# A change to a kernel

A Trainium2 kernel in Tile. Each change is traced through the code before it is run; then its result is given, and at the end why.

## The reference

~~~python
import numpy as np
import jax
import jax.numpy as jnp
def _softmax(x, axis=-1):
    return jax.nn.softmax(x, axis=axis)
def _gelu(x):
    return jax.nn.gelu(x, approximate=True)
def _silu(x):
    return jax.nn.silu(x)
def _sigmoid(x):
    return jax.nn.sigmoid(x)
def _layernorm(x, axis=-1, eps=1e-05):
    m = jnp.mean(x, axis=axis, keepdims=True)
    v = jnp.var(x, axis=axis, keepdims=True)
    return (x - m) / jnp.sqrt(v + eps)
def _scatter_add(tgt, idx, src, axis=0):
    return tgt.at[idx].add(src)
def _segment_sum(src, seg, n):
    return jax.ops.segment_sum(src, seg, n)
kernel_name = 'mk_adaln_ffn_d1_seqx_r4_e85548'
def setup_inputs(seed: int=0):
    np.random.seed(seed)
    _w = jnp.asarray
    def _rec_inputs():
        import jax
        import jax.numpy as jnp
        _rk = jax.random.key(seed)
        x = 7.971e-05 + 1 * jax.random.normal(jax.random.fold_in(_rk, 1), (16, 256, 256), jnp.float32)
        _lenS = 256 - jax.random.randint(jax.random.fold_in(_rk, 7), (16,), 0, max(1, 256 // 4) + 1, jnp.int32)
        _lenS2 = 256 - jax.random.randint(jax.random.fold_in(_rk, 8), (16,), 0, max(1, 256 // 4) + 1, jnp.int32)
        itok_B_0_6 = jax.random.randint(jax.random.fold_in(_rk, 11), (16,), 0, 7, jnp.int32)
        return (x, itok_B_0_6)
    x, itok_B_0_6 = _rec_inputs()
    def _L0_cond_setup():
        import jax, jax.numpy as jnp
        import numpy as np
        N_PROFILES = 8
        HIDDEN = 256
        BOTTLENECK = 128
        EPS = 1e-05
        key = jax.random.key(seed)
        ks = jax.random.split(key, 8)
        B, S, H, K, P = (16, 512, HIDDEN, BOTTLENECK, N_PROFILES)
        down_w = jax.random.normal(ks[0], (P, H, K), dtype=jnp.float32) * (1.0 / np.sqrt(H))
        down_b = jax.random.normal(ks[1], (P, K), dtype=jnp.float32) * 0.01
        up_w = jax.random.normal(ks[2], (P, K, H), dtype=jnp.float32) * (1.0 / np.sqrt(K))
        up_b = jax.random.normal(ks[3], (P, H), dtype=jnp.float32) * 0.01
        ln_g = jnp.ones((P, H), dtype=jnp.float32)
        ln_b = jnp.zeros((P, H), dtype=jnp.float32)
        hidden = jax.random.normal(ks[4], (B, S, H), dtype=jnp.float32)
        profile_ids = jax.random.randint(ks[5], (B,), 0, P)
        return {'hidden': hidden, 'profile_ids': profile_ids, 'down_w': down_w, 'down_b': down_b, 'up_w': up_w, 'up_b': up_b, 'ln_g': ln_g, 'ln_b': ln_b}
    _L0_cond_all = _L0_cond_setup()
    _L0_cond_in = {k: v for k, v in _L0_cond_all.items() if k in ('down_w', 'down_b', 'up_w', 'up_b', 'ln_g', 'ln_b')}
    del _L0_cond_all
    def _L0_ffn_setup():
        import jax, jax.numpy as jnp
        import numpy as np
        TOP_K = 2
        def _mlp(x, w1, b1, w2, b2):
            h = jax.nn.gelu(jnp.einsum('bsd,di->bsi', x, w1) + b1)
            return jnp.einsum('bsi,id->bsd', h, w2) + b2
        key = jax.random.key(seed)
        ks = jax.random.split(key, 8)
        B, S, D, I, E = (2, 512, 256, 1024, 8)
        s_in = 1.0 / np.sqrt(D)
        s_mid = 1.0 / np.sqrt(I)
        return {'x': jax.random.normal(ks[0], (B, S, D), jnp.float32), 'gate_w': jax.random.normal(ks[1], (D, E), jnp.float32) * s_in, 'gate_b': jnp.zeros((E,), jnp.float32), 'sh_w1': jax.random.normal(ks[2], (D, I), jnp.float32) * s_in, 'sh_b1': jnp.zeros((I,), jnp.float32), 'sh_w2': jax.random.normal(ks[3], (I, D), jnp.float32) * s_mid, 'sh_b2': jnp.zeros((D,), jnp.float32), 'ew1': jax.random.normal(ks[4], (E, D, I), jnp.float32) * s_in, 'eb1': jnp.zeros((E, I), jnp.float32), 'ew2': jax.random.normal(ks[5], (E, I, D), jnp.float32) * s_mid, 'eb2': jnp.zeros((E, D), jnp.float32)}
    _L0_ffn_all = _L0_ffn_setup()
    _L0_ffn_in = {k: v for k, v in _L0_ffn_all.items() if k in ('gate_w', 'gate_b', 'sh_w1', 'sh_b1', 'sh_w2', 'sh_b2', 'ew1', 'eb1', 'ew2', 'eb2')}
    del _L0_ffn_all
    return {'x': x, 'itok_B_0_6': itok_B_0_6, 'L0_cond_down_w': _L0_cond_in['down_w'], 'L0_cond_down_b': _L0_cond_in['down_b'], 'L0_cond_up_w': _L0_cond_in['up_w'], 'L0_cond_up_b': _L0_cond_in['up_b'], 'L0_cond_ln_g': _L0_cond_in['ln_g'], 'L0_cond_ln_b': _L0_cond_in['ln_b'], 'L0_ffn_gate_w': _L0_ffn_in['gate_w'], 'L0_ffn_gate_b': _L0_ffn_in['gate_b'], 'L0_ffn_sh_w1': _L0_ffn_in['sh_w1'], 'L0_ffn_sh_b1': _L0_ffn_in['sh_b1'], 'L0_ffn_sh_w2': _L0_ffn_in['sh_w2'], 'L0_ffn_sh_b2': _L0_ffn_in['sh_b2'], 'L0_ffn_ew1': _L0_ffn_in['ew1'], 'L0_ffn_eb1': _L0_ffn_in['eb1'], 'L0_ffn_ew2': _L0_ffn_in['ew2'], 'L0_ffn_eb2': _L0_ffn_in['eb2']}
def reference(x, itok_B_0_6, L0_cond_down_w, L0_cond_down_b, L0_cond_up_w, L0_cond_up_b, L0_cond_ln_g, L0_cond_ln_b, L0_ffn_gate_w, L0_ffn_gate_b, L0_ffn_sh_w1, L0_ffn_sh_b1, L0_ffn_sh_w2, L0_ffn_sh_b2, L0_ffn_ew1, L0_ffn_eb1, L0_ffn_ew2, L0_ffn_eb2):
    import jax
    import jax.numpy as jnp
    def _L0_cond_ref(hidden, profile_ids, down_w, down_b, up_w, up_b, ln_g, ln_b):
        import jax, jax.numpy as jnp
        import numpy as np
        N_PROFILES = 8
        HIDDEN = 256
        BOTTLENECK = 128
        EPS = 1e-05
        Wd = down_w[profile_ids]
        bd = down_b[profile_ids][:, None]
        Wu = up_w[profile_ids]
        bu = up_b[profile_ids][:, None]
        g = ln_g[profile_ids][:, None]
        b = ln_b[profile_ids][:, None]
        z = jax.nn.relu(jnp.einsum('bsh,bhk->bsk', hidden, Wd) + bd)
        y = hidden + jnp.einsum('bsk,bkh->bsh', z, Wu) + bu
        mu = jnp.mean(y, axis=-1, keepdims=True)
        var = jnp.mean(jnp.square(y - mu), axis=-1, keepdims=True)
        return (y - mu) * jax.lax.rsqrt(var + EPS) * g + b
    def _L0_ffn_ref(x, gate_w, gate_b, sh_w1, sh_b1, sh_w2, sh_b2, ew1, eb1, ew2, eb2):
        import jax, jax.numpy as jnp
        import numpy as np
        TOP_K = 2
        def _mlp(x, w1, b1, w2, b2):
            h = jax.nn.gelu(jnp.einsum('bsd,di->bsi', x, w1) + b1)
            return jnp.einsum('bsi,id->bsd', h, w2) + b2
        E = ew1.shape[0]
        router_probs = jax.nn.softmax(jnp.einsum('bsd,de->bse', x, gate_w) + gate_b, axis=-1)
        expert_values, expert_indices = jax.lax.top_k(router_probs, k=TOP_K)
        expert_values = expert_values / (jnp.sum(expert_values, axis=-1, keepdims=True) + 1e-09)
        h = jax.nn.gelu(jnp.einsum('bsd,edi->bsei', x, ew1) + eb1)
        all_outputs = jnp.einsum('bsei,eid->bsed', h, ew2) + eb2
        one_hot = jax.nn.one_hot(expert_indices, E, dtype=x.dtype)
        weights_E = (one_hot * expert_values[..., None]).sum(axis=2)
        moe_out = jnp.einsum('bse,bsed->bsd', weights_E, all_outputs)
        return x + _mlp(x, sh_w1, sh_b1, sh_w2, sh_b2) + moe_out
    x = x + _L0_ffn_ref(_L0_cond_ref(x, itok_B_0_6, L0_cond_down_w, L0_cond_down_b, L0_cond_up_w, L0_cond_up_b, L0_cond_ln_g, L0_cond_ln_b), L0_ffn_gate_w, L0_ffn_gate_b, L0_ffn_sh_w1, L0_ffn_sh_b1, L0_ffn_sh_w2, L0_ffn_sh_b2, L0_ffn_ew1, L0_ffn_eb1, L0_ffn_ew2, L0_ffn_eb2)
    return x
_drawn_inputs = setup_inputs
def setup_inputs(seed=0):
    import zlib
    import numpy as np
    out = dict(_drawn_inputs(seed))
    spreads = {'L0_cond_ln_g': (1.0, 0.2),
     'L0_cond_ln_b': (0.0, 0.1),
     'L0_ffn_gate_b': (0.0, 0.1),
     'L0_ffn_sh_b1': (0.0, 0.1),
     'L0_ffn_sh_b2': (0.0, 0.1),
     'L0_ffn_eb1': (0.0, 0.339),
     'L0_ffn_eb2': (0.0, 0.1)}
    factors = {'L0_cond_down_b': 3.595, 'L0_cond_up_b': 3.505}
    for name, (base, spread) in spreads.items():
        noise = np.random.default_rng([zlib.crc32(name.encode()), seed]).standard_normal(out[name].shape)
        drawn = base * np.exp(spread * noise) if base else spread * noise
        out[name] = jnp.asarray(drawn.astype(out[name].dtype))
    for name, factor in factors.items():
        out[name] = (out[name] * factor).astype(out[name].dtype)
    return out
~~~

## The kernel

This version passes the check below.

~~~python
from contextlib import ExitStack
import concourse.bass as bass
import concourse.tile as tile
from concourse import mybir
from concourse.bass import ds
from concourse.masks import make_identity
from concourse._compat import with_exitstack
F32 = mybir.dt.float32
F16 = mybir.dt.float16
BF16 = mybir.dt.bfloat16
I32 = mybir.dt.int32
AF = mybir.ActivationFunctionType
ALU = mybir.AluOpType
AX = mybir.AxisListType
PSUM = bass.MemoryType.PSUM
DRAM = bass.MemoryType.DRAM
P = 128
NB = 16
S = 256
D = 256
FF = 1024
E = 8
NT = NB * S
NTILE = NT // P
NC = FF // P
KC = D // P
BLK = 256
NBLK = (2 * NT + E * (BLK - 1)) // BLK
NDYN = NBLK - E
NV = E * NT + NDYN * BLK
NBUF = 3
GRPS = (4, 4, 4, 4, 4, 4, 4, 4)
G0 = tuple(sum(GRPS[:g]) for g in range(len(GRPS) + 1))
TG = 1024
P0_AT = 5
RATIO = 1.3
N_ACT = 8
N_TAB = 4
N_AHEAD = 24
ALT = (3, 5, 7)
MANUAL = ('SP',)
SCAT = 2
MID = ()
O_W1 = 0
O_W2 = 2 * KC * FF
WCOLS = O_W2 + 2 * NC * D
TAILF = 11 + D
EXP_MASK = 0x7F800000
S_BITS = float((127 + 14 + 127) << 23)
R_BITS = float(14 << 23)
LN_EPS = 1e-5
RSQRT_SEED = float(0x5F3759DF)
@with_exitstack
def adapter_moe_kernel(
    ctx: ExitStack,
    tc: tile.TileContext,
    x: bass.AP,
    xT: bass.AP,
    ids: bass.AP,
    adp: bass.AP,
    rows: bass.AP,
    lngb: bass.AP,
    gate_w: bass.AP,
    gate_b: bass.AP,
    ew: bass.AP,
    eb2: bass.AP,
    sb2: bass.AP,
    out: bass.AP,
):
    nc = tc.nc
    keep = ctx.enter_context(tc.tile_pool(name="keep", bufs=1))
    hp = ctx.enter_context(tc.tile_pool(name="hp", bufs=2))
    dp = ctx.enter_context(tc.tile_pool(name="dp", bufs=1, space=DRAM))
    ps_a = ctx.enter_context(tc.tile_pool(name="ps_a", bufs=3, space=PSUM))
    ps_y = ctx.enter_context(tc.tile_pool(name="ps_y", bufs=2, space=PSUM))
    ps_t = ctx.enter_context(tc.tile_pool(name="ps_t", bufs=3, space=PSUM))
    scr = dp.tile([E, P, WCOLS], F16, tag="scr", name="scr")
    scrt = dp.tile([E, P, TAILF], F32, tag="scrt", name="scrt")
    xrow = dp.tile([NT, 2 * D], F16, tag="xrow", name="xrow")
    idx = dp.tile([NV, 1], I32, tag="idx", name="idx")
    yrow = dp.tile([2 * NT + NV, D], F32, tag="yrow", name="yrow")
    def const(shape, dt, name):
        return keep.tile(shape, dt, tag=name, name=name)
    base = const([P, NTILE, D], F32, "base")
    xlnT = const([P, NB, 2, KC, S], F16, "xlnT")
    wsh = const([P, WCOLS], F16, "wsh")
    tsh = const([P, 11], F32, "tsh")
    L = const([P, NTILE, E], F32, "L")
    oh = const([P, 2, NTILE, E], F32, "oh")
    m1 = const([P, NTILE], F32, "m1")
    sli = const([P, 2, NTILE], I32, "sli")
    tst = [const([P, TAILF], F32, f"tst{i}") for i in range(NBUF)]
    ident = const([P, P], F16, "ident")
    make_identity(nc, ident)
    def pow2_scales(m, s_bits, r_bits):
        n = m.shape[1]
        e = hp.tile([P, n], I32, tag=f"p2e{n}", name=f"p2e{n}")
        nc.vector.tensor_scalar(m, m, 1e-18, None, ALU.max)
        nc.vector.tensor_scalar(e, m.bitcast(I32), EXP_MASK, None, ALU.bitwise_and)
        nc.vector.tensor_scalar(s_bits.bitcast(I32), e, -1.0, S_BITS, ALU.mult, ALU.add)
        nc.vector.tensor_scalar(r_bits.bitcast(I32), e, R_BITS, None, ALU.subtract)
    def allmax(dst, src):
        nc.gpsimd.partition_all_reduce(dst, src, P, bass.bass_isa.ReduceOp.max)
    ids_sb = const([1, NB], I32, "ids_sb")
    gw32 = const([P, KC, E], F32, "gw32")
    gb_t = const([P, 32], F32, "gb_t")
    sb2_b = const([P, D], F32, "sb2_b")
    gateb_b = const([P, E], F32, "gateb_b")
    amx0 = const([P, 3], F32, "amx0")
    amx = const([P, 3], F32, "amx")
    hbound = const([P, 1], F32, "hbound")
    mx = const([P, 2], F32, "mx")
    sx = const([P, 2], F32, "sx")
    rx = const([P, 2], F32, "rx")
    rlog = const([P, 1], F32, "rlog")
    gw = const([P, 2, KC, E], F16, "gw")
    def x_scales():
        nc.vector.tensor_reduce(amx0[:, 0:1], gb_t[:, 0:16], AX.X, ALU.max, apply_absolute_value=True)
        nc.vector.tensor_reduce(amx0[:, 1:2], gb_t[:, 16:32], AX.X, ALU.max, apply_absolute_value=True)
        nc.vector.tensor_reduce(amx0[:, 2:3], gw32, AX.XY, ALU.max, apply_absolute_value=True)
        allmax(amx, amx0)
        nc.vector.tensor_tensor(hbound, amx[:, 0:1], amx[:, 1:2], ALU.add)
        nc.vector.tensor_scalar(hbound, hbound, 256.0, None, ALU.mult)
        nc.vector.tensor_scalar(mx[:, 0:1], amx[:, 0:1], 16.0, amx[:, 1:2], ALU.mult, ALU.add)
        nc.vector.tensor_copy(mx[:, 1:2], amx[:, 2:3])
        pow2_scales(mx, sx, rx)
        nc.vector.tensor_tensor(rlog, rx[:, 0:1], rx[:, 1:2], ALU.mult)
        nc.vector.tensor_scalar(gw[:, 0], gw32, sx[:, 1:2], None, ALU.mult)
        nc.vector.scalar_tensor_tensor(
            gw[:, 1], gw32, sx[:, 1:2], gw[:, 0], ALU.mult, ALU.subtract
        )
    pooled = []
    def anchor(ins):
        pooled[:] = [getattr(ins, "ins", ins)]
    def rsqrt(pool, r, var, n):
        V = nc.vector
        t = pool.tile([P, n], F32, tag=f"rs_t{n}", name="rs_t")
        a = pool.tile([P, n], F32, tag=f"rs_a{n}", name="rs_a")
        V.tensor_scalar(a, var, LN_EPS, None, ALU.add)
        yield
        V.tensor_scalar(
            r.bitcast(I32), a.bitcast(I32), -0.5, RSQRT_SEED, ALU.mult, ALU.add
        )
        yield
        for _ in range(3):
            V.scalar_tensor_tensor(t, r, -0.5, r, ALU.mult, ALU.mult)
            yield
            V.tensor_tensor(t, t, a, ALU.mult)
            yield
            V.scalar_tensor_tensor(r, t, 1.5, r, ALU.add, ALU.mult)
            yield
    half = const([P, 2], F32, "half")
    nc.gpsimd.memset(half, 0.5)
    warm = const([P, 2], F32, "warm")
    def mlp_steps(xin, w, tail, evac, act_hi=False):
        hh = hp.tile([P, 2, NC, BLK], F16, tag="hh", name="hh")
        w1 = w[:, O_W1 : O_W1 + 2 * KC * FF].rearrange("p (l k f) -> p l k f", l=2, k=KC)
        w2 = w[:, O_W2 : O_W2 + 2 * NC * D].rearrange("p (l c d) -> p l c d", l=2, c=NC)
        st = {}
        def g1(c):
            if c % 4 == 0:
                st["h"] = hp.tile([P, 4, BLK], F32, tag="h32", name="h32")
            h32 = st["h"]
            pa = ps_a.tile([P, BLK], F32, tag="pa", name="pa")
            seq = [(wl, xl, k) for k in range(KC) for wl, xl in ((0, 0), (0, 1), (1, 0))]
            for i, (wl, xl, k) in enumerate(seq):
                nc.tensor.matmul(
                    pa,
                    w1[:, wl, k, c * P : (c + 1) * P],
                    xin[:, xl, k, :],
                    start=i == 0,
                    stop=i == len(seq) - 1,
                )
            nc.scalar.activation(
                h32[:, c % 4, :],
                pa,
                AF.Gelu_apprx_tanh,
                bias=tail[:, c : c + 1],
                scale=tail[:, 8:9],
            )
            if c % 4 == 3:
                hi = hh[:, 0, c - 3 : c + 1, :]
                if act_hi:
                    nc.scalar.activation(hi, h32, AF.Copy, scale=tail[:, 9:10])
                else:
                    nc.vector.tensor_scalar(hi, h32, tail[:, 9:10], None, ALU.mult)
                later.append(
                    lambda: nc.vector.scalar_tensor_tensor(
                        hh[:, 1, c - 3 : c + 1, :], h32, tail[:, 9:10], hi,
                        ALU.mult, ALU.subtract,
                    )
                )
        def g2(c):
            if c == 0:
                st["py"] = ps_y.tile([P, 2, D], F32, tag="py", name="py")
            py = st["py"]
            t = c // 4
            seq = [
                (hl, wl, k)
                for k in range((c % 4) * 2, (c % 4) * 2 + 2)
                for hl, wl in ((0, 0), (0, 1), (1, 0))
            ]
            for i, (hl, wl, k) in enumerate(seq):
                mm = nc.tensor.matmul(
                    py[:, t, :],
                    hh[:, hl, k, t * P : (t + 1) * P],
                    w2[:, wl, k, :],
                    start=c % 4 == 0 and i == 0,
                    stop=c % 4 == 3 and i == len(seq) - 1,
                )
                last_mm[:] = [getattr(mm, "ins", mm)]
            if c == 7:
                later.append(lambda: evac(py))
        return g1, g2
    pend = []
    last_mm = []
    later = []
    def settle(n):
        for f in later[:n]:
            f()
        del later[:n]
    def unit_steps(unit):
        g1, g2 = unit
        prev = pend.pop() if pend else None
        pend.append(g2)
        for c in range(NC):
            n = len(later)
            g1(c)
            settle(n)
            yield
            if prev is not None:
                n = len(later)
                prev(c)
                settle(n)
                if c == NC - 1:
                    settle(9)
                yield
    def run_unit(unit):
        for _ in unit_steps(unit):
            pass
    def flush():
        g2 = pend.pop()
        settle(9)
        for c in range(NC):
            g2(c)
        settle(9)
    def shared_unit(b, act_hi=False):
        def evac(py):
            dst = base[:, 2 * b : 2 * b + 2, :]
            nc.vector.scalar_tensor_tensor(dst, py, tsh[:, 10:11], dst, ALU.mult, ALU.add)
        return mlp_steps(xlnT[:, b], wsh, tsh, evac, act_hi)
    wst = []
    junk = [xlnT[:, NB - 2 : NB].rearrange("p b l k s -> p (b l k s)")]
    def alloc_wst(pool):
        i = len(wst)
        wst.append(pool.tile([P, WCOLS], F16, tag=f"wst{i}", name=f"wst{i}", bufs=1))
    def prep_half(e, h):
        n = 2056 - 8 * h
        if e in ALT:
            o = 2 * 1024 + h * 2 * 2056
            t = xlnT.rearrange("p b l k s -> p (b l k s)")[:, o : o + 2 * n].bitcast(F32)
        else:
            t = wp.tile([P, 2056], F32, tag="wf", name="wf", bufs=2)
        nc.sync.dma_start(t[:, 0:n], ew[e, :, h * 2056 : h * 2056 + n])
        return t
    def prep_load(e):
        return [prep_half(e, h) for h in range(2)]
    class Prep:
        def __init__(self, e, wf):
            self.e, self.wf = e, wf
            self.m0 = wp.tile([P, 3], F32, tag="m0", name="m0")
            self.m = wp.tile([P, 3], F32, tag="m", name="m")
            self.sc = wp.tile([P, 3], F32, tag="sc", name="sc")
            self.rc = wp.tile([P, 3], F32, tag="rc", name="rc")
            self.tl = wp.tile([P, 11], F32, tag="tl", name="tl")
        def square(self, h):
            o = 2 * h
            nc.scalar.activation(
                junk[0], self.wf[h][:, 0:2048], AF.Square, accum_out=self.m0[:, o : o + 1]
            )
        def bmax(self):
            nc.vector.tensor_reduce(
                self.m0[:, 1:2], self.wf[0][:, 2048:2056], AX.X, ALU.max,
                apply_absolute_value=True,
            )
        def root(self, h):
            m0, o = self.m0, 2 * h
            nc.gpsimd.tensor_tensor(m0[:, o : o + 1], m0[:, o : o + 1], half[:, 0:1], ALU.pow)
        def reduce(self, lo, hi):
            allmax(self.m[:, lo:hi], self.m0[:, lo:hi])
        def hscale(self):
            m = self.m
            nc.vector.tensor_scalar(m[:, 1:2], m[:, 0:1], hbound, m[:, 1:2], ALU.mult, ALU.add)
        def scales(self, lo, hi):
            pow2_scales(self.m[:, lo:hi], self.sc[:, lo:hi], self.rc[:, lo:hi])
        def tail1(self, tl):
            nc.vector.tensor_copy(tl[:, 0:8], self.wf[0][:, 2048:2056])
            nc.vector.tensor_tensor(tl[:, 8:9], rx[:, 0:1], self.rc[:, 0:1], ALU.mult)
            nc.vector.tensor_copy(tl[:, 9:10], self.sc[:, 1:2])
        def tail2(self, tl):
            rc = self.rc
            nc.vector.tensor_tensor(tl[:, 10:11], rc[:, 1:2], rc[:, 2:3], ALU.mult)
        def scale_steps(self):
            self.square(0)
            yield
            self.square(1)
            yield
            self.bmax()
            nc.gpsimd.tensor_tensor(
                self.m0[:, 0:3:2], self.m0[:, 0:3:2], half, ALU.pow
            )
            self.reduce(0, 3)
            yield
            self.hscale()
            self.scales(0, 3)
            self.tail1(self.tl)
            self.tail2(self.tl)
            yield
        def weights(self):
            return wsh if self.e == E else wst[self.e % NBUF]
        def hi(self, h):
            w, o = self.weights(), (O_W1, O_W2)[h]
            nc.scalar.activation(
                w[:, o : o + 2048], self.wf[h][:, 0:2048], AF.Copy,
                scale=self.sc[:, 2 * h : 2 * h + 1],
            )
        def lo(self, h):
            w, o = self.weights(), (O_W1, O_W2)[h]
            nc.vector.scalar_tensor_tensor(
                w[:, o + 2048 : o + 4096], self.wf[h][:, 0:2048],
                self.sc[:, 2 * h : 2 * h + 1], w[:, o : o + 2048], ALU.mult, ALU.subtract,
            )
        def split_steps(self):
            e, tail = self.e, tst[self.e % NBUF]
            nc.vector.tensor_copy(tail[:, 0:11], self.tl)
            nc.sync.dma_start(tail[:, 11 : 11 + D], eb2[e : e + 1, :].partition_broadcast(P))
            for h in range(2):
                self.hi(h)
                yield
                self.lo(h)
                yield
        def steps(self):
            yield from self.scale_steps()
            yield from self.split_steps()
    def run(steps):
        for _ in steps:
            pass
    def store_split(e):
        for o in (O_W1, O_W2):
            nc.sync.dma_start(scr[e, :, o : o + 4096], wst[e % NBUF][:, o : o + 4096])
        nc.sync.dma_start(scrt[e], tst[e % NBUF])
    def adapter_load(ap, b, early=None):
        xt = ap.tile([P, 2, D], F32, tag="xt", name="xt", bufs=6)
        nc.sync.dma_start(xt, x[b * S : (b + 1) * S, :].rearrange("(t p) d -> p t d", p=P))
        xTt = ap.tile([P, KC, S], F32, tag="xTt", name="xTt", bufs=4)
        nc.sync.dma_start(xTt, xT[b])
        if early is not None:
            early()
        pid = nc.sync.value_load(ids_sb[0:1, b : b + 1], min_val=0, max_val=7)
        wa = ap.tile([P, 513], F32, tag="wa", name="wa", bufs=4)
        nc.sync.dma_start(wa, adp[ds(pid, 1)].rearrange("o p f -> (o p) f"))
        rw = ap.tile([P, 3, D], F32, tag="rw", name="rw", bufs=6)
        nc.sync.dma_start(
            rw.rearrange("p r d -> p (r d)"), rows[ds(pid, 1), :].partition_broadcast(P)
        )
        return xt, xTt, wa, rw
    def adapter_x(ap, loaded):
        y, xTt, wa, rw = loaded
        anchor(nc.gpsimd.tensor_tensor(y, y, rw[:, 0:1, :].broadcast_to([P, 2, D]), ALU.add))
        return y, xTt, wa, rw
    def adapter_z(ap, loaded):
        y, xTt, wa, rw = loaded
        pz = ps_t.tile([P, S], F32, tag="pt", name="pz")
        for k in range(KC):
            nc.tensor.matmul(
                pz, wa[:, k * P : (k + 1) * P], xTt[:, k, :], start=k == 0, stop=k == KC - 1
            )
        zT = ap.tile([P, S], F32, tag="zT", name="zT")
        return zT, lambda: nc.scalar.activation(zT, pz, AF.Relu, bias=wa[:, 512:513])
    def adapter_up(loaded, zT):
        wa = loaded[2]
        py = ps_t.tile([P, 2, D], F32, tag="pt", name="pya")
        for t in range(2):
            nc.tensor.matmul(
                py[:, t, :], zT[:, t * P : (t + 1) * P], wa[:, 256:512], start=True, stop=True
            )
        return py
    def adapter_stats(ap, loads, pys):
        n = len(loads)
        st = ap.tile([P, 2 * n, 6], F32, tag=f"st{n}", name="st")
        mv = ap.tile([P, 2 * n, 2], F32, tag=f"mv{n}", name="mv")
        rstd = ap.tile([P, 2 * n], F32, tag=f"rstd{n}", name="rstd")
        for i in range(n):
            y = loads[i][0]
            nc.vector.tensor_tensor(y, pys[i], y, ALU.add)
            yield 600
            for t in range(2):
                nc.vector.bn_stats(st[:, 2 * i + t, :], y[:, t, :])
                yield 335
        for j in range(2 * n):
            nc.vector.bn_aggr(mv[:, j, :], st[:, j, :])
            yield
        yield from rsqrt(ap, rstd, mv[:, :, 1], 2 * n)
        for i in range(n):
            y, xTt, wa, rw = loads[i]
            yield (rw, y, mv[:, 2 * i : 2 * i + 2, :], rstd[:, 2 * i : 2 * i + 2])
    def adapter_ln(b, st):
        rw, y, mv, rstd = st
        xn = base[:, 2 * b : 2 * b + 2, :]
        for t in range(2):
            nc.vector.scalar_tensor_tensor(
                y[:, t, :], y[:, t, :], mv[:, t, 0:1], rw[:, 1, :], ALU.subtract, ALU.mult
            )
            yield 396
        for t in range(2):
            nc.vector.scalar_tensor_tensor(
                xn[:, t, :], y[:, t, :], rstd[:, t : t + 1], rw[:, 2, :], ALU.mult, ALU.add
            )
            yield 396
    def adapter_hi(ap, b):
        hl = ap.tile([P, 2, 2, D], F16, tag="hl", name="hl")
        xn = base[:, 2 * b : 2 * b + 2, :]
        nc.scalar.activation(hl[:, :, 0, :], xn, AF.Copy, scale=sx[:, 0:1])
        return hl
    def adapter_lo(b, hl):
        xn = base[:, 2 * b : 2 * b + 2, :]
        ins = nc.vector.scalar_tensor_tensor(
            hl[:, :, 1, :], xn, sx[:, 0:1], hl[:, :, 0, :], ALU.mult, ALU.subtract
        )
        nc.sync.dma_start(
            xrow[b * S : (b + 1) * S, :].rearrange("(t p) f -> p t f", p=P),
            hl.rearrange("p t l d -> p t (l d)"),
        )
        return getattr(ins, "ins", ins)
    def adapter_T(b, hl):
        pt = ps_t.tile([P, 2, KC, S], F16, tag="pt", name="ptx")
        for t in range(2):
            for l in range(2):
                for k in range(KC):
                    nc.tensor.transpose(
                        pt[:, l, k, t * P : (t + 1) * P],
                        hl[:, t, l, k * P : (k + 1) * P],
                        ident,
                    )
        return lambda: nc.scalar.activation(xlnT[:, b], pt, AF.Copy)
    def gate(b):
        pg = ps_t.tile([P, 2, E], F32, tag="pt", name="pg")
        for t in range(2):
            tok = slice(t * P, (t + 1) * P)
            seq = [(xl, wl, k) for k in range(KC) for xl, wl in ((0, 0), (0, 1), (1, 0))]
            for i, (xl, wl, k) in enumerate(seq):
                nc.tensor.matmul(
                    pg[:, t, :], xlnT[:, b, xl, k, tok], gw[:, wl, k, :],
                    start=i == 0, stop=i == len(seq) - 1,
                )
        return lambda: nc.vector.scalar_tensor_tensor(
            L[:, 2 * b : 2 * b + 2, :], pg, rlog,
            gateb_b.unsqueeze(1).broadcast_to([P, 2, E]), ALU.mult, ALU.add,
        )
    def iota_f(n, name, base=0, step=1, cm=0, dt=F32):
        ti = const([P, n], I32, name + "_i")
        nc.gpsimd.iota(ti, pattern=[[step, n]], base=base, channel_multiplier=cm)
        if dt is I32:
            return ti
        tf = const([P, n], dt, name)
        nc.vector.tensor_copy(tf, ti)
        return tf
    rev8 = iota_f(E, "rev8", base=E, step=-1)
    vbase = iota_f(E, "vbase", step=NT)
    iota128 = iota_f(P, "iota128", dt=F16)
    iota_p = iota_f(1, "iota_p", cm=1)
    tokid = iota_f(2 * NTILE, "tokid", step=P, cm=1, dt=I32)
    ltri = const([P, P], F16, "ltri")
    nc.vector.tensor_scalar(ltri, iota128, iota_p, None, ALU.is_gt)
    ones = const([P, P], F16, "ones")
    nc.vector.memset(ones, 1.0)
    mc = const([P, len(GRPS) + 1, E], F16, "mc")
    nc.vector.memset(mc[:, 0, :], 0.0)
    def route_top(rp, g):
        V = nc.vector
        j0, GRP = G0[g], GRPS[g]
        TJ = [P, GRP, E]
        js = slice(j0, j0 + GRP)
        rev_b = rev8.unsqueeze(1).broadcast_to(TJ)
        def rt(shape, dt, name):
            return rp.tile(shape, dt, tag=name, name=name)
        def first_max(src, m, o):
            i = rt([P, GRP], F32, "imax")
            t = rt(TJ, F32, "fm")
            V.tensor_reduce(m, src, AX.X, ALU.max)
            yield
            V.tensor_tensor(t, src, m.unsqueeze(2).broadcast_to(TJ), ALU.is_ge)
            yield
            V.tensor_tensor(t, t, rev_b, ALU.mult)
            yield
            V.tensor_reduce(i, t, AX.X, ALU.max)
            yield
            V.tensor_tensor(o, rev_b, i.unsqueeze(2).broadcast_to(TJ), ALU.is_equal)
            yield
        Lg = L[:, js, :]
        yield from first_max(Lg, m1[:, js], oh[:, 0, js, :])
        L2 = rt(TJ, F32, "L2")
        V.scalar_tensor_tensor(L2, oh[:, 0, js, :], -3.0e38, Lg, ALU.mult, ALU.add)
        yield
        m2 = rt([P, GRP], F32, "m2")
        yield from first_max(L2, m2, oh[:, 1, js, :])
        M = rt(TJ, F16, "M")
        V.tensor_tensor(M, oh[:, 0, js, :], oh[:, 1, js, :], ALU.add)
        yield
        ms = rt([P, E], F32, "ms")
        V.tensor_reduce(ms, M.rearrange("p j e -> p e j"), AX.X, ALU.add)
        yield
        V.tensor_tensor(mc[:, g + 1, :], mc[:, g, :], ms, ALU.add)
        yield
        yield M
    def route(rp, g):
        for v in route_top(rp, g):
            if v is not None:
                M = v
            yield None
        yield from route_slots(rp, g, M)
    def route_slots(rp, g, M):
        V = nc.vector
        j0, GRP = G0[g], GRPS[g]
        TJ = [P, GRP, E]
        js = slice(j0, j0 + GRP)
        def rt(shape, dt, name):
            return rp.tile(shape, dt, tag=name, name=name)
        pr = ps_t.tile(TJ, F32, tag="pt", name="pr")
        nc.tensor.matmul(pr, ltri, M, start=True, stop=False)
        for j in range(GRP - 1):
            n = GRP - 1 - j
            nc.tensor.matmul(
                pr[:, j + 1 :, :], ones, M[:, j : j + 1, :].broadcast_to([P, n, E]),
                start=False, stop=False,
            )
        nc.tensor.matmul(
            pr, ones, mc[:, g : g + 1, :].broadcast_to(TJ), start=False, stop=True
        )
        slot = rt(TJ, F32, "slot")
        V.tensor_tensor(slot, pr, vbase.unsqueeze(1).broadcast_to(TJ), ALU.add)
        yield
        t2 = rt([P, 2, GRP, E], F32, "t2")
        V.tensor_tensor(
            t2, oh[:, :, js, :], slot.unsqueeze(1).broadcast_to([P, 2, GRP, E]), ALU.mult
        )
        yield
        sl = rt([P, 2, GRP], F32, "sl")
        V.tensor_reduce(sl, t2, AX.X, ALU.add)
        yield
        V.tensor_copy(sli[:, :, js], sl)
        yield
        todo.extend((c, j) for j in range(j0, j0 + GRP) for c in range(2))
    todo = []
    def scatter_ids(n):
        for _ in range(min(n, len(todo))):
            c, j = todo.pop(0)
            with tc.issue_after(pooled[0]):
                ins = nc.gpsimd.indirect_dma_start(
                    out=idx[:, :],
                    out_offset=bass.IndirectOffsetOnAxis(ap=sli[:, c, j : j + 1], axis=0),
                    in_=tokid[:, c * NTILE + j : c * NTILE + j + 1],
                    in_offset=None,
                )
            apart("isc", ins)
    def apart(group, ins):
        ins = getattr(ins, "ins", ins)
        tc.declare_no_dep(ins, group=group, reason="rows of the scatters differ")
        tc.add_to_no_dep_group(group, ins)
    meta = const([P, 2, NDYN], I32, "meta")
    itab = const([P, 2, NBLK], I32, "itab")
    gtab = const([P, 2, NBLK], I32, "gtab")
    NTH = NT // BLK
    thr = iota_f(NTH, "thr", step=BLK)
    io8 = iota_f(E, "io8")
    ios = iota_f(NDYN, "ios")
    q1 = const([P, 1], F32, "q1")
    nc.vector.tensor_scalar(q1, iota_p, float(E), None, ALU.subtract)
    isdyn = const([P, 1], F32, "isdyn")
    nc.vector.tensor_scalar(isdyn, iota_p, float(E), None, ALU.is_ge)
    stat_row = const([P, 1], F32, "stat_row")
    nc.vector.tensor_scalar(stat_row, iota_p, float(E), float(NTH), ALU.is_lt, ALU.mult)
    nc.vector.tensor_tensor(stat_row, stat_row, iota_p, ALU.mult)
    vrow = const([P, E], F32, "vrow")
    nc.vector.tensor_scalar(vrow, vbase, 1.0 / BLK, 1.0, ALU.mult, ALU.add)
    ident32 = const([P, P], F32, "ident32")
    nc.vector.tensor_copy(ident32, ident)
    counted = []
    def block_table(rp, ahead):
        V = nc.vector
        def rt(shape, dt, name):
            return rp.tile(shape, dt, tag=name, name=name)
        pc = ps_t.tile([P, E], F32, tag="pt", name="pc")
        mm = nc.tensor.matmul(pc, ones, mc[:, len(GRPS), :], start=True, stop=True)
        counted.append(getattr(mm, "ins", mm))
        cnt = rt([P, E], F32, "cnt")
        V.tensor_copy(cnt, pc)
        c1 = rt([P, E, NTH], F32, "c1")
        V.tensor_tensor(
            c1,
            cnt.unsqueeze(2).broadcast_to([P, E, NTH]),
            thr.unsqueeze(1).broadcast_to([P, E, NTH]),
            ALU.is_gt,
        )
        nb = rt([P, E], F32, "nb")
        V.tensor_reduce(nb, c1[:, :, 1:], AX.X, ALU.add)
        ea = rt([P, E], F32, "ea")
        eb = rt([P, E], F32, "eb")
        V.tensor_copy(ea, nb)
        ends, dst = ea, eb
        for sh in (1, 2, 4):
            V.tensor_copy(dst[:, 0:sh], ends[:, 0:sh])
            V.tensor_tensor(dst[:, sh:], ends[:, sh:], ends[:, : E - sh], ALU.add)
            ends, dst = dst, ends
        off = rt([P, E], F32, "off")
        V.tensor_tensor(off, nb, ends, ALU.subtract)
        V.tensor_tensor(off, off, vrow, ALU.add)
        ce = rt([P, E], F32, "ce")
        ebp = rt([P, 1], F32, "ebp")
        row = rt([P, 1], F32, "row")
        inv = rt([P, 1], F32, "inv")
        rowi = rt([P, 1], I32, "rowi")
        V.tensor_scalar(ce, ends, q1, None, ALU.is_le)
        V.tensor_reduce(ebp, ce, AX.X, ALU.add)
        V.scalar_tensor_tensor(ce, io8, ebp, off, ALU.is_equal, ALU.mult)
        V.tensor_reduce(row, ce, AX.X, ALU.add)
        V.tensor_scalar(inv, ebp, float(E), float(E * NTH), ALU.is_equal, ALU.mult)
        V.tensor_tensor(row, row, inv, ALU.add)
        V.tensor_scalar(row, row, q1, isdyn, ALU.add, ALU.mult)
        V.tensor_scalar(row, row, stat_row, float(NV // BLK - 1), ALU.add, ALU.min)
        V.tensor_copy(rowi, row)
        itT = rt([P, BLK], I32, "itT")
        nc.gpsimd.indirect_dma_start(
            out=itT[:, :],
            out_offset=None,
            in_=idx.rearrange("(r c) o -> r (c o)", c=BLK),
            in_offset=bass.IndirectOffsetOnAxis(ap=rowi[:, 0:1], axis=0),
        )
        itf = rt([P, BLK], F32, "itf")
        V.tensor_copy(itf, itT)
        with tc.issue_after(counted[0]):
            ahead()
        pi = ps_t.tile([P, 2, P], F32, tag="pt", name="pi")
        with tc.issue_after(last_mm[0]):
            for t in range(2):
                nc.tensor.transpose(pi[:, t, :], itf[:, t * P : (t + 1) * P], ident32)
        V.tensor_copy(itab, pi[:, :, 0:NBLK])
        V.tensor_scalar(gtab, itab, NT - 1, None, ALU.bitwise_and)
        TD = [P, NDYN, E]
        c2 = rt(TD, F32, "c2")
        V.tensor_tensor(
            c2,
            ends.unsqueeze(1).broadcast_to(TD),
            ios.unsqueeze(2).broadcast_to(TD),
            ALU.is_le,
        )
        ext = rt([P, NBUF + NDYN], F32, "ext")
        V.tensor_copy(ext[:, 0:NBUF], io8[:, E - NBUF : E])
        V.tensor_reduce(ext[:, NBUF:], c2, AX.X, ALU.add)
        V.tensor_scalar(ext[:, NBUF:], ext[:, NBUF:], float(E - 1), None, ALU.min)
        chg = rt([P, NDYN], F32, "chg")
        V.tensor_tensor(chg, ext[:, NBUF:], ext[:, 0:NDYN], ALU.not_equal)
        V.tensor_copy(meta[:, 0, :], ext[:, NBUF:])
        V.tensor_copy(meta[:, 1, :], chg)
    w1t = const([P, NTILE], F32, "w1t")
    w2t = const([P, NTILE], F32, "w2t")
    def top2_weights(rp):
        V = nc.vector
        T8 = [P, NTILE, E]
        def rt(shape, name):
            return rp.tile(shape, F32, tag=name, name=name, bufs=1)
        tmp = rt(T8, "tmp")
        ex = rt(T8, "ex")
        V.tensor_tensor(tmp, L, m1.unsqueeze(2).broadcast_to(T8), ALU.subtract)
        nc.scalar.activation(ex, tmp, AF.Exp)
        rs = rt([P, NTILE], "rs")
        V.tensor_reduce(rs, ex, AX.X, ALU.add)
        V.reciprocal(rs, rs)
        pv = rt([P, 2, NTILE], "pv")
        for c in range(2):
            V.tensor_tensor(tmp, ex, oh[:, c], ALU.mult)
            V.tensor_reduce(pv[:, c, :], tmp, AX.X, ALU.add)
            V.tensor_tensor(pv[:, c, :], pv[:, c, :], rs, ALU.mult)
        den = rt([P, NTILE], "den")
        V.tensor_tensor(den, pv[:, 0, :], pv[:, 1, :], ALU.add)
        V.tensor_scalar(den, den, 1e-9, None, ALU.add)
        V.reciprocal(den, den)
        V.tensor_tensor(w1t, pv[:, 0, :], den, ALU.mult)
        V.tensor_tensor(w2t, pv[:, 1, :], den, ALU.mult)
    alloc_wst(keep)
    wp = ctx.enter_context(tc.tile_pool(name="wp", bufs=2))
    with tc.tile_pool(name="ap", bufs=2) as ap, tc.tile_pool(name="rp", bufs=1) as rp:
        fill = xlnT[:, NB - 3].rearrange("p l k s -> p (l k s)").bitcast(I32)[:, 0 : NV // P]
        nc.gpsimd.iota(fill, pattern=[[1, NV // P]], base=2 * NT, channel_multiplier=NV // P)
        def shared_steps():
            for b in range(NB):
                for _ in unit_steps(shared_unit(b, act_hi=b < N_ACT)):
                    yield False
                yield True
        fillers = shared_steps()
        clock = {"pe": 0.0, "dve": 0.0}
        delayed = []
        def at(k, f):
            delayed.append([k, f])
            return delayed[-1]
        def force(d):
            if d in delayed:
                delayed.remove(d)
                d[1]()
        def substep():
            next(fillers)
            clock["pe"] += 650
            clock["dve"] += 190
            scatter_ids(SCAT)
            for d in list(delayed):
                d[0] -= 1
                if d[0] <= 0:
                    delayed.remove(d)
                    d[1]()
        def dve(ns):
            clock["dve"] += ns
            while clock["pe"] < clock["dve"] * RATIO:
                substep()
        def pe(ns, k=0):
            clock["pe"] += ns
            for _ in range(k):
                substep()
        def merge(*gens):
            res = [[] for _ in gens]
            live = list(range(len(gens)))
            while live:
                for g in list(live):
                    v = next(gens[g], "end")
                    if v == "end":
                        live.remove(g)
                    elif v is None or isinstance(v, int):
                        dve(v or 75)
                    else:
                        res[g].append(v)
            return res
        def chain(*gens):
            for g in gens:
                yield from g
        def call(f, ns=75):
            f()
            yield ns
        def whole_unit():
            while not next(fillers, True):
                pass
        ET = mybir.EngineType
        ALLE = {ET.SP, ET.PE, ET.DVE, ET.Activation}
        ld, hl, ys = {}, {}, {}
        with tc.manual_schedule(engines=ALLE | {ET.Pool}):
            nc.scalar.activation(warm, half, AF.Gelu_apprx_tanh)
            nc.sync.dma_start(ids_sb, ids)
            def first():
                nc.sync.dma_start(gb_t, lngb)
                nc.sync.dma_start(gw32, gate_w)
            ld[0] = adapter_load(ap, 0, first)
            wf = [prep_half(E, 0)]
            ld[1] = adapter_load(ap, 1)
            wf.append(prep_half(E, 1))
            nc.sync.dma_start(gateb_b, gate_b.partition_broadcast(P))
            nc.sync.dma_start(idx.rearrange("(p c) o -> p (c o)", p=P), fill)
            ld[2] = adapter_load(ap, 2)
            ld[3] = adapter_load(ap, 3)
            x_scales()
            def up(b):
                z, f = adapter_z(ap, ld[b])
                f()
                return adapter_up(ld[b], z)
            def now(gen):
                return [v for v in gen if not (v is None or isinstance(v, int))]
            adapter_x(ap, ld[0])
            py = up(0)
            ps = Prep(E, wf)
            ps.square(0)
            (ys[0],) = now(adapter_stats(ap, [ld[0]], [py]))
            ps.bmax()
            ps.root(0)
            ps.reduce(0, 2)
            now(adapter_ln(0, ys.pop(0)))
            hl[0] = adapter_hi(ap, 0)
            py = up(1)
            ps.square(1)
            ps.hscale()
            ps.scales(0, 2)
            adapter_lo(0, hl[0])
            adapter_x(ap, ld[1])
            ps.root(1)
            ps.reduce(2, 3)
            ps.hi(0)
            adapter_T(0, hl[0])()
            ps.tail1(tsh)
            ps.lo(0)
            ps.scales(2, 3)
            ps.tail2(tsh)
            (ys[1],) = now(adapter_stats(ap, [ld[1]], [py]))
            ps.hi(1)
            now(adapter_ln(1, ys.pop(1)))
            hl[1] = adapter_hi(ap, 1)
            ps.lo(1)
            started = adapter_lo(1, hl[1])
            adapter_x(ap, ld[2])
            adapter_x(ap, ld[3])
        with tc.manual_schedule(engines={ET.SP}):
            NP = NB // 2
            lev, pys, preps = [], [], None
            def rest(n):
                for _ in range(n):
                    yield 0
            def ups(bs, n):
                yield from rest(n)
                zs = []
                for b in bs:
                    z, f = adapter_z(ap, ld[b])
                    pe(1708)
                    zs.append((b, z, at(2, f)))
                    yield 0
                yield from rest(3)
                for b, z, d in zs:
                    force(d)
                    pys.append(adapter_up(ld[b], z))
                    pe(1708)
                    yield 0
            def norm(bs, n):
                yield from rest(n)
                for i, b in enumerate(bs):
                    for j, ns in enumerate(adapter_ln(b, ys[b])):
                        yield ns
                        if i and j == 1:
                            hl[bs[0]] = adapter_hi(ap, bs[0])
                adapter_lo(bs[0], hl[bs[0]])
                yield 663
                hl[bs[1]] = adapter_hi(ap, bs[1])
                yield from rest(3)
                adapter_lo(bs[1], hl[bs[1]])
                yield 663
            def prep_calls():
                for _ in range(3):
                    yield from rest(4)
                    next(preps, None)
                    yield 0
            def step(p):
                nonlocal lev, pys, preps
                if p + 1 < NP:
                    for b in (2 * p + 2, 2 * p + 3):
                        ld[b] = adapter_load(ap, b)
                        adapter_x(ap, ld[b])
                if p == P0_AT:
                    preps = Prep(0, prep_load(0)).steps()
                if p == 1:
                    at(1, adapter_T(1, hl[1]))
                    pe(856, 1)
                for f in lev:
                    f()
                lev = []
                segs = []
                if p < NP:
                    segs.append(None)
                if 4 * (p - 1) in G0[1:] and p - 2 < NP:
                    g = G0.index(4 * (p - 1)) - 1
                    segs.append(route(rp, g))
                if 1 < p and p - 1 < NP:
                    segs.append(norm((2 * p - 2, 2 * p - 1), 7 if p < NP else 0))
                if p + 1 < NP:
                    segs.append(ups((2 * p + 2, 2 * p + 3), 9))
                if preps is not None:
                    segs.append(prep_calls())
                old = pys
                pys = []
                if p < NP:
                    segs[0] = adapter_stats(ap, [ld[2 * p], ld[2 * p + 1]], old)
                res = merge(*segs)
                if p < NP:
                    ys[2 * p], ys[2 * p + 1] = res[0]
                if p - 1 < NP:
                    ds_ = []
                    if p > 1:
                        for b in (2 * p - 2, 2 * p - 1):
                            ds_.append(at(1, adapter_T(b, hl[b])))
                            pe(856, 1)
                    pe(0, 1)
                    for d in ds_:
                        force(d)
                    for b in (2 * p - 2, 2 * p - 1):
                        lev.append(gate(b))
                        pe(300)
                if preps is not None:
                    next(preps, None)
            with tc.issue_after(started):
                merge(ups((2, 3), 0))
                step(1)
            for p in range(2, NP + 3):
                step(p)
            while delayed:
                substep()
            print("A used", clock)
            if preps is not None:
                run(preps)
            scatter_ids(99)
            nc.sync.dma_start(sb2_b, sb2.partition_broadcast(P))
            def ahead():
                for _ in range(N_AHEAD):
                    next(fillers)
            block_table(rp, ahead)
        with tc.issue_after(counted[0]):
            for _ in range(N_TAB):
                whole_unit()
    junk[0] = xlnT[:, 0:2].rearrange("p b l k s -> p (b l k s)")
    cp = ctx.enter_context(tc.tile_pool(name="cp", bufs=3))
    alloc_wst(cp)
    alloc_wst(cp)
    last_gather = []
    def block_gather(s):
        xg = cp.tile([P, 2, 2 * D], F16, tag="xg", name="xg", bufs=4)
        for t in range(2):
            ins = nc.gpsimd.indirect_dma_start(
                out=xg[:, t, :],
                out_offset=None,
                in_=xrow[:, :],
                in_offset=bass.IndirectOffsetOnAxis(ap=gtab[:, t, s : s + 1], axis=0),
            )
        last_gather[:] = [getattr(ins, "ins", ins)]
        return xg
    def block_weights(s):
        q = s - E
        e = nc.sync.value_load(meta[0:1, 0, q : q + 1], min_val=0, max_val=E - 1)
        chg = nc.sync.value_load(meta[0:1, 1, q : q + 1], min_val=0, max_val=1)
        kw = dict(cond=chg, cond_hint=False)
        src = scr[ds(e, 1)].rearrange("o p f -> (o p) f")
        w = wst[s % NBUF]
        nc.sync.dma_start(tst[s % NBUF], scrt[ds(e, 1)].rearrange("o p f -> (o p) f"), **kw)
        for lo in (O_W1, O_W2):
            nc.sync.dma_start(w[:, lo : lo + 4096], src[:, lo : lo + 4096], **kw)
    def block_T(xg):
        pt = ps_t.tile([P, 2, KC, BLK], F16, tag="pt", name="ptg")
        for t in range(2):
            for l in range(2):
                for k in range(KC):
                    o = l * D + k * P
                    nc.tensor.transpose(
                        pt[:, l, k, t * P : (t + 1) * P], xg[:, t, o : o + P], ident
                    )
        xgT = cp.tile([P, 2, KC, BLK], F16, tag="xgT", name="xgT", bufs=2)
        nc.vector.tensor_copy(xgT, pt)
        return xgT
    def block_unit(s, xgT):
        tail = tst[s % NBUF]
        def evac(py):
            ysb = cp.tile([P, 2, D], F32, tag="ysb", name="ysb", bufs=2)
            nc.vector.scalar_tensor_tensor(
                ysb, py, tail[:, 10:11],
                tail[:, 11 : 11 + D].unsqueeze(1).broadcast_to([P, 2, D]),
                ALU.mult, ALU.add,
            )
            for t in range(2):
                ins = nc.gpsimd.indirect_dma_start(
                    out=yrow[:, :],
                    out_offset=bass.IndirectOffsetOnAxis(ap=itab[:, t, s : s + 1], axis=0),
                    in_=ysb[:, t, :],
                    in_offset=None,
                )
                apart("ysc", ins)
        return mlp_steps(xgT, wst[s % NBUF], tail, evac)
    def combine_load(g):
        yl = wst[g % NBUF].bitcast(F32).rearrange("p (c j d) -> p c j d", c=2, d=D)
        for c in range(2):
            r0 = c * NT + g * TG
            nc.sync.dma_start(
                yl[:, c], yrow[r0 : r0 + TG, :].rearrange("(j p) d -> p j d", p=P)
            )
        return yl
    def combine(b, yl):
        for t in range(2):
            j = 2 * b + t
            for c, w in ((0, w1t), (1, w2t)):
                nc.vector.scalar_tensor_tensor(
                    base[:, j, :], yl[:, c, j % (TG // P), :], w[:, j : j + 1], base[:, j, :],
                    ALU.mult, ALU.add,
                )
        nc.sync.dma_start(
            out[b * S : (b + 1) * S, :].rearrange("(t p) d -> p t d", p=P),
            base[:, 2 * b : 2 * b + 2, :],
        )
    def add_x(b):
        xr = cp.tile([P, 2, D], F32, tag="xr", name="xr", bufs=2)
        nc.sync.dma_start(xr, x[b * S : (b + 1) * S, :].rearrange("(t p) d -> p t d", p=P))
        bb = base[:, 2 * b : 2 * b + 2, :]
        nc.gpsimd.tensor_tensor(bb, bb, xr, ALU.add)
        nc.gpsimd.tensor_tensor(bb, bb, sb2_b.unsqueeze(1).broadcast_to([P, 2, D]), ALU.add)
    with tc.manual_schedule(engines={ET.SP}):
        xg = {s: block_gather(s) for s in range(3)}
        run(Prep(1, prep_load(1)).steps())
        nxt = Prep(2, prep_load(2))
        store_split(0)
        store_split(1)
        run(nxt.scale_steps())
        xgT = {0: block_T(xg.pop(0))}
        for s in range(NBLK):
            if s + 3 < NBLK:
                xg[s + 3] = block_gather(s + 3)
            for n, _ in enumerate(unit_steps(block_unit(s, xgT.pop(s)))):
                if n == 6 and s + 1 < NBLK:
                    xgT[s + 1] = block_T(xg.pop(s + 1))
            e = s + 2
            if e < E:
                if e + 1 < E:
                    wf = prep_load(e + 1)
                run(nxt.split_steps())
                store_split(e)
                if e + 1 < E:
                    nxt = Prep(e + 1, wf)
                    run(nxt.scale_steps())
            elif e < NBLK:
                block_weights(e)
            if s in MID:
                whole_unit()
            if s == 12:
                top2_weights(cp)
            if s > 12 and s - 13 < NB:
                with tc.issue_after(last_gather[0]):
                    add_x(s - 13)
        with tc.issue_after(last_mm[0]):
            for _ in fillers:
                pass
            flush()
            yl = {g: combine_load(g) for g in range(NBUF)}
            for b in range(NB):
                g = b * S // TG
                if b * S % TG == 0 and g not in yl:
                    yl[g] = combine_load(g)
                combine(b, yl[g])
def _layout(i):
    import numpy as np
    a = {k: np.asarray(v) for k, v in i.items()}
    x = a["x"]
    pre, ffn = "L0_cond_", "L0_ffn_"
    wd = a[pre + "down_w"].reshape(8, KC, P, P).transpose(0, 2, 1, 3).reshape(8, P, KC * P)
    adp = np.concatenate([wd, a[pre + "up_w"], a[pre + "down_b"][:, :, None]], axis=2)
    rows = np.concatenate([a[pre + "up_b"], a[pre + "ln_g"], a[pre + "ln_b"]], axis=1)
    lngb = np.concatenate(
        [a[pre + "ln_g"].reshape(P, 16), a[pre + "ln_b"].reshape(P, 16)], axis=1
    )
    w1 = np.concatenate([a[ffn + "ew1"], a[ffn + "sh_w1"][None]])
    w2 = np.concatenate([a[ffn + "ew2"], a[ffn + "sh_w2"][None]])
    b1 = np.concatenate([a[ffn + "eb1"], a[ffn + "sh_b1"][None]])
    n = E + 1
    ew = np.concatenate(
        [
            w1.reshape(n, KC, P, FF).transpose(0, 2, 1, 3).reshape(n, P, KC * FF),
            b1.reshape(n, NC, P).transpose(0, 2, 1),
            w2.reshape(n, NC, P, D).transpose(0, 2, 1, 3).reshape(n, P, NC * D),
        ],
        axis=2,
    )
    return {
        "x": x.reshape(NT, D),
        "xT": x.reshape(NB, S, KC, P).transpose(0, 3, 2, 1),
        "ids": a["itok_B_0_6"].reshape(1, NB),
        "adp": adp,
        "rows": rows,
        "lngb": lngb,
        "gate_w": a[ffn + "gate_w"].reshape(KC, P, E).transpose(1, 0, 2),
        "gate_b": a[ffn + "gate_b"].reshape(1, E),
        "ew": ew,
        "eb2": a[ffn + "eb2"],
        "sb2": a[ffn + "sh_b2"].reshape(1, D),
    }
def kernel(**inputs):
    import numpy as _np
    import concourse.bacc as _bacc
    import concourse.tile as _tile
    from concourse import mybir as _mybir
    from concourse.bass_utils import run_bass_kernel_spmd as _run
    nc = _bacc.Bacc("TRN2", target_bir_lowering=False, num_devices=1)
    arrays, args = {}, []
    for name, a in _layout(inputs).items():
        a = _np.ascontiguousarray(a)
        arrays[f"in_{name}_dram"] = a
        args.append(
            nc.dram_tensor(
                f"in_{name}_dram", a.shape, _mybir.dt.from_np(a.dtype), kind="ExternalInput"
            ).ap()
        )
    args.append(nc.dram_tensor("out_0_dram", (NT, D), F32, kind="ExternalOutput").ap())
    with _tile.TileContext(nc) as tc:
        adapter_moe_kernel(tc, *args)
    r = _run(nc, [arrays], core_ids=[0])
    return r.results[0]["out_0_dram"].reshape(NB, S, D)
~~~

## The check

Each version is built for the chip and then run in the instruction-level simulator with its race detector on. The run must end, and the outputs must be finite and agree with the reference within bounds. A version can fail by a data race, a semaphore race, a deadlock, NaN or inf, wrong values, a read of memory that it has not written, or a refusal by the build. The simulator fills memory that was never written with NaN and refuses most reads of bytes that still belong to an earlier tile. Tile gives a tile its slot at its first write; tiles of one tag take their slots in the order in which the code first writes them, while other ready work may be reordered; a deadlock over slots is found when the kernel is built.

## Change 1, to the kernel above

~~~diff
--- before.py
+++ after.py
@@ -35,8 +35,8 @@
 P0_AT = 5
 RATIO = 1.3
 N_ACT = 8
-N_TAB = 4
-N_AHEAD = 24
+N_TAB = 2
+N_AHEAD = 20
 ALT = (3, 5, 7)
 MANUAL = ('SP',)
 SCAT = 2
~~~

### Trace

1. Hunk 1, line 1: `N_TAB` goes from 4 to 2, so two fewer `whole_unit()` calls follow `block_table`. Line 2: `N_AHEAD` goes from 24 to 20, so four fewer `next(fillers)` calls run inside `ahead()`. No shape, tag, slot or semaphore is written differently. What moves is the place in program order where shared units read `xlnT[:, b]`, `wsh`, `hh` and the `pa`/`py` banks.

2. Is any filler lost? Leftover units run in `for _ in fillers: pass`, then `flush()`, both before `combine`. All 16 units still exist, and `pend` chains through block units as before. `evac` and `add_x` both add into `base`, so their exchange is harmless. Nothing is lost; the live question is whether a late unit still finds its input.

3. Who overwrites `xlnT` after phase A? `junk[0]` becomes `xlnT[:, 0:2]`. `prep_half` for `ALT = (3, 5, 7)` uses `o = 2 * 1024 + h * 2 * 2056` with length `2 * n`. One batch holds 2·2·256 = 1024 fp16 elements. Half h=0 covers 2048..6159 (n=2056). Half h=1 starts at 6160 and covers 4096 elements, up to 10255. Batch 10 begins at 10240, so its first 16 elements (high part, k=0, tokens 0..15) are overwritten. `prep_load(3)` is called at s=0 (e=2), so the g1 steps of units 0..10 must be emitted before then.

4. How many fillers does phase A take? Unit 0 has no `prev`: 8 yields plus `yield True`, 9 steps. Each later unit takes 16+1 = 17. Each substep adds 650 to pe and 190 to dve, a net 650 − 1.3·190 = 403 against `RATIO`.

5. The dve additions, with None or 0 counting as 75:
 - Stats, p=1..7: 2·(600+670) + 4·75 + 11·75 = 3665, times 7 = 25655.
 - Norm, p=2..8: 8·396 + 2·663 + 225 = 4719, times 7, plus 525 for six of them = 36183.
 - Route, p=2..9: 19 yields, 1425, times 8 = 11400.
 - Ups: 525 first, then six of 1200 = 7725.
 - Prep calls, p=5..10: 1125·6 = 6750.
 The total is 87713.

6. The pe additions: seven `ups` of 4·1708 = 47824. Step 1 adds 856+600, and steps 2..8 add 1712+600 each, giving 17640. The total is 65464. Forced substeps are inside the same balance. The surplus left at p=8 is used up by p=9 and p=10, whose 3675 of dve is worth 4777. So N is the ceiling of (114026.9 − 65464)/403 = 120.5, which is 121. `delayed` is empty by then.

7. Before the change: 121+24 = 145 = 9+8·17, exactly the end of unit 8. Four whole units then emit 9..12, so unit 10 is safe.

8. After the change: 121+20 = 141 = 9+7·17+13, inside unit 8. The first `whole_unit()` merely finishes unit 8 and the second emits unit 9. Units 10..15 remain. `MID = ()` emits none in the block loop, so unit 10 is traced only in the closing fillers, after the loads for experts 3, 5 and 7.

9. Does dependency tracking rescue it? It orders the late matmul after the DMA into the same `xlnT` tile, since the program writes first and reads later. That is no race and no unwritten read, but the matmul receives raw fp32 halves of expert 7's last eight w2 columns as fp16. Units 11..15 lie above element 10255 and stay intact. `junk[0]` touches only batches 0 and 1, whose units are done.

10. What values appear? Per partition, eight of the 16 elements are low fp32 mantissa halves. Over 128 partitions that is 1024 nearly random words, of which about 1 in 32 has an all-ones fp16 exponent, roughly 32 NaN or inf patterns. `xin[:, xl, k, :]` feeds them into `pa`, then the gelu, `hh`, `py` and `base` for batch 10.

11. Slots: `hh` and `h32` rotate through `hp` in unit order, and `pa`/`py` are allocated and consumed as before, so no cycle appears. The only fault found is the clobbered head of batch 10. Its garbage would be wrong even if finite, but non-finite patterns among 1024 words are nearly certain, so the forecast is NaN or inf at the late unit 10.

Verdict before the run: it produces NaN or inf (chance of passing: 4 in 100).

### Result

The version produced NaN or inf.

~~~text
NonfiniteError: xlnT_78 has 18 nan elements, 0.054931640625%
~~~

## Trying a fix

Steps 3 and 8 hold the fault: `xlnT_78` is the `xlnT` operand, and 18 of 0.054931640625% means 32768 elements, one 128 by 256 `xin` slice. A repair must emit unit 10 before `prep_load(3)`; using `MID` there keeps both changed counts.

~~~diff
--- before.py
+++ after.py
@@ -41,5 +41,5 @@
 MANUAL = ('SP',)
 SCAT = 2
-MID = ()
+MID = (0,)
 O_W1 = 0
 O_W2 = 2 * KC * FF
@@ -1004,4 +1004,6 @@
                 if n == 6 and s + 1 < NBLK:
                     xgT[s + 1] = block_T(xg.pop(s + 1))
+            if s in MID:
+                whole_unit()
             e = s + 2
             if e < E:
@@ -1015,6 +1017,4 @@
             elif e < NBLK:
                 block_weights(e)
-            if s in MID:
-                whole_unit()
             if s == 12:
                 top2_weights(cp)
~~~

At s=0 the fillers stand at the end of unit 9, so the moved call emits all of unit 10 before the load for expert 3; units 11 to 15 lie beyond element 10255. The `pend` chain still runs block 0's second half before `wst[0]` is refilled. The new wait of that load on unit 10 needs only earlier DMAs, so no cycle is expected. A miscounted boundary or a scheduling fault remains a small risk. Chance of passing: 90 in 100.

The patched version passed the check.

The run confirms that the patch cures the fault: unit 10 reads batch 10 before the load for expert 3. The moved `MID` call was tested only with `(0,)`, and not on a chip. It gives up part of the postponement, since unit 10 leaves the closing fillers. "A repair must emit unit 10 before `prep_load(3)`" is too strong: staging that ends below element 10240 and stays clear of `junk[0]` would also do.

## Why change 1 failed

The rule comes from the code: a batch of `xlnT`, once written, must be read before its bytes serve as staging. Before the change, `N_AHEAD = 24` ended phase A's fillers exactly at the end of unit 8, and the four calls of `N_TAB` then emitted units 9 to 12, so batch 10 was read ahead of `prep_load(3)`. A chip would be harmed too: the program itself orders the overwrite before the read (not run).

The trace in hindsight. The forecast was right. Steps 3 and 8 decided it, and they hold. Step 8 rests on the 121 of steps 5 and 6, which recount to 87713 of dve, 65464 of pe and 48562.9/403 = 120.5. The runs fit the count without fixing it: the failure needs a phase A count of at most 124, and the pass of the patched version one of at least 108. Step 10's "roughly 32 NaN or inf patterns" was an expectation; the message counts 18 NaN. The result agrees with step 9: the message names the contents of `xlnT` and no race.

To carry over. When a change moves work past a point where its input buffer is reused as staging, compute the last element the staging covers and count the emitted steps to see whether each reader of those elements still comes first; a unit-sized call may only finish a partly emitted unit.
